# A change to a kernel

A Trainium2 kernel in Tile for eight cores. Each change is traced through the code before it is run; then its result is given, and at the end why.

## The inputs

From the reference program:

~~~python
kernel_name = 'mk_adj_preln_d4_adj_r2_e48ccd'
~~~

The reference program's inputs, by name, type and shape, before any split over the cores:

~~~text
x: bfloat16 [4096, 128]
adj: bfloat16 [4096, 4096]
L0_gnn_W_in: bfloat16 [128, 128]
L0_gnn_W_out: bfloat16 [128, 128]
L2_gnn_weight: bfloat16 [256, 128]
L3_gnn_W: bfloat16 [128, 128]
L3_gnn_b: bfloat16 [128]
~~~

## The kernel

This version passes the check below.

~~~python
from concourse import mybir
from concourse.masks import make_identity
BF = mybir.dt.bfloat16
F32 = mybir.dt.float32
ALU = mybir.AluOpType
ACT = mybir.ActivationFunctionType
CORES = ("core_a", "core_b", "hbm")
G = [list(range(8))]
EPS = 1e-5
def input_shard_spec():
    return {"x": (CORES, None), "adj": (CORES, None)}
def kernel(tc, ins, outs):
    nc = tc.nc
    x, adj, out = ins["x"], ins["adj"], outs[0]
    from contextlib import ExitStack
    with ExitStack() as ctx:
        sb = ctx.enter_context(tc.sbuf_pool(name="sb", bufs=1))
        wk = ctx.enter_context(tc.sbuf_pool(name="wk", bufs=3))
        ps = ctx.enter_context(tc.psum_pool(name="ps", bufs=1))
        A0 = [sb.tile([128, 512], BF, name=f"A0_{b}") for b in range(4)]
        A = [None] + [sb.tile([128, 4, 512], BF, name=f"A{s}") for s in range(1, 8)]
        AT = [sb.tile([128, 2, 512], BF, name=f"AT{j}") for j in range(14)]
        S7 = sb.tile([128, 16, 128], BF, name="S7")
        AT7 = sb.tile([128, 2, 512, 2], BF, name="BT")
        xs = sb.tile([128, 4, 128], BF, name="xs")
        wio = sb.tile([128, 256], BF, name="wio")
        wa = sb.tile([128, 128], BF, name="wa")
        wb = sb.tile([128, 128], BF, name="wb")
        w3 = sb.tile([128, 128], BF, name="w3")
        b3 = sb.tile([128, 2, 128], BF, name="b3")
        bb = sb.tile([128, 128], BF, name="bb")
        ones = sb.tile([128, 128], BF, name="ones")
        ftp = [sb.tile([128, 2, 128], BF, name=f"ftp{h}") for h in range(5)]
        ident = sb.tile([128, 128], BF, name="ident")
        ctx.enter_context(tc.manual_schedule(engines={mybir.EngineType.PE, mybir.EngineType.DVE, mybir.EngineType.Activation, mybir.EngineType.SP, mybir.EngineType.Pool}))
        nc.scalar.dma_start(out=wio[:, 0:128], in_=ins["L0_gnn_W_in"][:, :])
        nc.scalar.dma_start(out=wio[:, 128:256], in_=ins["L0_gnn_W_out"][:, :])
        nc.scalar.preload_act_table(ACT.Sqrt)
        make_identity(nc, ident[:])
        nc.sync.dma_start(out=xs[:], in_=x.rearrange("(p b) f -> p b f", b=4))
        av = adj.rearrange("(p b) j -> p b j", b=4)
        for b in range(4):
            nc.sync.dma_start(out=A0[b][:], in_=av[:, b, 0:512])
        for s in range(1, 8):
            nc.sync.dma_start(out=A[s][:], in_=av[:, :, s * 512:(s + 1) * 512])
        nc.sync.dma_start(out=S7[:], in_=adj.rearrange("(a g) (s k r) -> s k a g r", g=16, s=8, k=4)[7])
        nc.gpsimd.memset(b3[:], 0.0)
        nc.gpsimd.memset(ones[:], 1.0)
        for h in range(5):
            nc.gpsimd.memset(ftp[h][:], 0.0)
        warm = sb.tile([128, 512], BF, name="warm")
        nc.vector.memset(warm[:], 0.0)
        def bank(tag, bufs, shape=(128, 512), dt=F32):
            return ps.tile(list(shape), dt, name=tag, tag=tag, bufs=bufs)
        def keep_warm(n, cols=512):
            dump = bank("misc", 2)
            for _ in range(n):
                nc.tensor.matmul(dump[:, 0:cols], warm[:, 0:128], warm[:, 0:cols], start=True, stop=True)
        keep_warm(5)
        gall = sb.tile([128, 8, 516], BF, name="gall")
        rs0 = [sb.tile([128, 8, 258], BF, name=f"rs0_{h}") for h in range(2)]
        rs1 = [sb.tile([128, 8, 128], BF, name=f"rs1_{c}") for c in range(4)]
        h2a = [sb.tile([128, 8, 128], BF, name=f"h2a_{c}") for c in range(4)]
        h3a = [sb.tile([128, 8, 128], BF, name=f"h3a_{c}") for c in range(4)]
        x1a = [sb.tile([128, 8, 128], BF, name=f"x1a_{c}") for c in range(4)]
        fin = [sb.tile([128, 8, 256], BF, name=f"fin_{c}") for c in range(5)]
        bufs = [gall, *rs0, *rs1, *h2a, *h3a, *x1a, *fin]
        nsem = len(bufs)
        gi = sb.tile([128, 4, 129], BF, name="gi")
        go = sb.tile([128, 4, 129], BF, name="go")
        snd0 = [sb.tile([128, 8, 2, 129], BF, name=f"snd0_{h}") for h in range(2)]
        snd1 = [sb.tile([128, 8, 128], BF, name=f"snd1_{c}") for c in range(4)]
        h1 = [sb.tile([128, 128], BF, name=f"h1_{b}") for b in range(4)]
        h2 = [sb.tile([128, 128], BF, name=f"h2_{c}") for c in range(4)]
        h2T = [sb.tile([128, 128], BF, name=f"h2T_{c}") for c in range(4)]
        h3 = [sb.tile([128, 128], BF, name=f"h3_{c}") for c in range(4)]
        x1s = [sb.tile([128, 128], BF, name=f"x1s_{c}") for c in range(4)]
        xo = [sb.tile([128, 2, 128], BF, name=f"xo_{c}") for c in range(5)]
        xp = [sb.tile([128, 128], F32, name=f"xp_{b}") for b in range(4)]
        x1 = [sb.tile([128, 128], F32, name=f"x1_{b}") for b in range(4)]
        x2 = [sb.tile([128, 128], F32, name=f"x2_{b}") for b in range(4)]
        x3p = [sb.tile([128, 2, 128], F32, name=f"x3_{h}") for h in range(2)]
        x3 = [x3p[b // 2][:, b % 2, :] for b in range(4)]
        eps = sb.tile([128, 1], F32, name="eps")
        nc.vector.memset(eps[:], EPS)
        def layernorm_relu(dst, src):
            st = wk.tile([128, 6], F32, name="st", bufs=4)
            mv = wk.tile([128, 2], F32, name="mv", bufs=4)
            rstd = wk.tile([128, 1], F32, name="rstd", bufs=4)
            r = wk.tile([128, 128], F32, name="r", bufs=4)
            def variance():
                nc.vector.bn_aggr(mv[:], st[:])
                nc.scalar.activation(rstd[:], mv[:, 1:2], ACT.Sqrt, bias=eps[:])
            return [lambda: nc.vector.bn_stats(st[:], src),
                    variance,
                    lambda: nc.vector.tensor_scalar(r[:], src, mv[:, 0:1], 0.0, ALU.subtract, ALU.max),
                    lambda: nc.vector.reciprocal(rstd[:], rstd[:]),
                    lambda: nc.vector.tensor_scalar(dst, r[:], rstd[:], None, ALU.mult)]
        def weave(first, second=(), lag=0):
            first, second = list(first), list(second)
            for i in range(max(len(first), lag + len(second))):
                if i < len(first):
                    first[i]()
                if 0 <= i - lag < len(second):
                    second[i - lag]()
        h0 = sb.tile([128, 4, 128], BF, name="h0")
        h0T = sb.tile([128, 4, 128], BF, name="h0T")
        nc.vector.memset(gi[:, :, 128:129], 1.0)
        nc.vector.memset(go[:, :, 128:129], 1.0)
        st0 = wk.tile([128, 4, 6], F32, name="st0", bufs=1)
        mv0 = wk.tile([128, 4, 2], F32, name="mv0", bufs=1)
        rs = wk.tile([128, 4], F32, name="rs", bufs=1)
        nm = wk.tile([128, 2], F32, name="nm", bufs=1)
        r0 = wk.tile([128, 2, 128], F32, name="r0", bufs=1)
        for b in range(4):
            nc.vector.bn_stats(st0[:, b, :], xs[:, b, :])
        for b in range(4):
            nc.vector.bn_aggr(mv0[:, b, :], st0[:, b, :])
        nc.scalar.activation(rs[:], mv0[:, :, 1:2].rearrange("p b o -> p (b o)"), ACT.Sqrt, bias=eps[:])
        for b in range(2):
            nc.vector.tensor_scalar(r0[:, b, :], xs[:, b, :], mv0[:, b, 0:1], 0.0, ALU.subtract, ALU.max)
        nc.vector.reciprocal(rs[:], rs[:])
        nc.vector.scalar_tensor_tensor(nm[:], mv0[:, 2:4, 0:1].rearrange("p b o -> p (b o)"), -1.0, rs[:, 2:4], ALU.mult, ALU.mult)
        for b in range(2):
            nc.vector.tensor_scalar(h0[:, b, :], r0[:, b, :], rs[:, b:b + 1], None, ALU.mult)
        for b in range(2, 4):
            nc.scalar.activation(h0[:, b, :], xs[:, b, :], ACT.Relu, bias=nm[:, b - 2:b - 1], scale=rs[:, b:b + 1])
        def tile_of(s, bq, b):
            return A[s][:, b, bq:512:4] if s else A0[b][:, bq:512:4]
        def project(h):
            pt = bank("misc", 2, (128, 256), BF)
            for k in range(2):
                nc.tensor.transpose(pt[:, k * 128:(k + 1) * 128], h0[:, 2 * h + k, :], ident[:])
            nc.vector.tensor_copy(h0T[:, 2 * h:2 * h + 2, :], pt[:].rearrange("p (b f) -> p b f", b=2))
        def project2(h):
            pg = bank("med", 2)
            for k in range(2):
                nc.tensor.matmul(pg[:, k * 256:(k + 1) * 256], h0T[:, 2 * h + k, :], wio[:], start=True, stop=True)
            v = pg[:].rearrange("p (k w f) -> p k w f", k=2, w=2)
            nc.vector.tensor_copy(go[:, 2 * h:2 * h + 2, 0:128], v[:, :, 1, :])
            nc.scalar.copy(gi[:, 2 * h:2 * h + 2, 0:128], v[:, :, 0, :])
        with tc.collective(replica_groups=G, shared_outs=[t[:] for t in bufs], sems=nsem) as cc:
            sem = dict(zip([id(t) for t in bufs], cc.sems))
            def bcast(dst, src, part=slice(0, 128), **how):
                inc = cc.remote_dma_broadcast_einops(dst[part, :, :], src, remote_sem=sem[id(dst)], **how)
                cc.wait_inc(sem[id(dst)], inc, acquire=[dst[:]])
            AG = dict(repeat="R p f -> S p R f")
            A2A = dict(rearrange="R p S f -> S p R f")
            def partials(s, hb):
                pc = bank("med" if hb == 0 else "misc", 2, (128, 2, 129))
                for bb in range(2):
                    for b in range(4):
                        nc.tensor.matmul(pc[:, bb, :], tile_of(s, 2 * hb + bb, b), go[:, b, :], start=b == 0, stop=b == 3)
                if s == 7 and hb == 1:
                    nc.scalar.copy(snd0[hb][:, s, :, :], pc[:])
                else:
                    nc.vector.tensor_copy(snd0[hb][:, s, :, :], pc[:])
            def transposes(s, hb, eng):
                tp = bank("big", 4, (128, 2, 512), BF)
                for bb in range(2):
                    for b in range(4):
                        nc.tensor.transpose(tp[:, bb, b * 128:(b + 1) * 128], tile_of(s, 2 * hb + bb, b), ident[:])
                if eng == "v":
                    nc.vector.tensor_copy(AT[2 * s + hb][:], tp[:])
                else:
                    nc.scalar.copy(AT[2 * s + hb][:], tp[:])
            tp0 = [bank("big", 4, (128, 2, 512), BF) for _ in range(2)]
            for b in range(4):
                for bq in range(4):
                    nc.tensor.transpose(tp0[bq // 2][:, bq % 2, b * 128:(b + 1) * 128], tile_of(0, bq, b), ident[:])
            project(0)
            project(1)
            project2(0)
            project2(1)
            for hb in range(2):
                nc.scalar.copy(AT[hb][:], tp0[hb][:])
            transposes(1, 0, "s")
            transposes(1, 1, "s")
            bcast(gall, gi[:].rearrange("p b f -> p (b f)"), **AG)
            for s in range(8):
                if s > 3:
                    transposes(2 + (s - 4) // 2, s % 2, "s")
                for hb in range(2):
                    partials(s, hb)
            for hb in range(2):
                bcast(rs0[hb], snd0[hb][:].rearrange("p s b f -> p s (b f)"), **A2A)
            def at(j):
                return AT[j // 2][:, j % 2, :] if j < 28 else AT7[:, j // 2 - 14, :, j % 2]
            def transposes7(h):
                i = S7[:].rearrange("p g r -> p (g r)").bitcast(F32).rearrange("p (g c h) -> p h g c", g=16, h=2)[:, h]
                o = AT7[:, h].rearrange("p n w -> p (n w)").bitcast(F32).rearrange("p (b a k) -> p k b a", b=4, k=4)
                nc.vector.transpose(o, i)
            rsum = sb.tile([128, 4, 129], F32, name="rsum")
            d0 = sb.tile([128, 4], F32, name="d0")
            inv0 = sb.tile([128, 4], F32, name="inv0")
            inv1 = sb.tile([128, 4], F32, name="inv1")
            z = sb.tile([128, 4], F32, name="z")
            def l0_sum(h):
                t4 = wk.tile([128, 4, 258], BF, name="t4", bufs=2)
                t2 = wk.tile([128, 2, 258], BF, name="t2", bufs=2)
                return [lambda: nc.vector.tensor_add(t4[:], rs0[h][:, 0:4, :], rs0[h][:, 4:8, :]),
                        lambda: nc.vector.tensor_add(t2[:], t4[:, 0:2, :], t4[:, 2:4, :]),
                        lambda: nc.vector.tensor_add(rsum[:, 2 * h:2 * h + 2, :].rearrange("p b f -> p (b f)"), t2[:, 0, :], t2[:, 1, :])]
            def l1_degrees():
                degc = rsum[:, :, 128:129].rearrange("p b o -> p (b o)")
                nc.gpsimd.tensor_scalar(z[:], degc, 0.0, None, ALU.is_equal)
                nc.gpsimd.tensor_add(inv1[:], degc, z[:])
                nc.vector.reciprocal(inv1[:], inv1[:])
                nc.gpsimd.tensor_scalar(z[:], z[:], -1.0, 1.0, ALU.mult, ALU.add)
                nc.gpsimd.tensor_mul(inv1[:], inv1[:], z[:])
            for i in range(6):
                transposes(4 + i // 2, i % 2, "s" if i % 2 else "v")
                if i in (2, 4):
                    transposes7(i // 2 - 1)
            nc.scalar.dma_start(out=wa[:], in_=ins["L2_gnn_weight"][0:128, :])
            nc.scalar.dma_start(out=wb[:], in_=ins["L2_gnn_weight"][128:256, :])
            nc.scalar.dma_start(out=w3[:], in_=ins["L3_gnn_W"][:, :])
            nc.scalar.dma_start(out=b3[0:1, :, :], in_=ins["L3_gnn_b"][None, None, :].to_broadcast([1, 2, 128]))
            nc.scalar.dma_start(out=bb[:], in_=ins["L3_gnn_b"][None, :].to_broadcast([128, 128]))
            def l0_degrees(h):
                degc = rsum[:, 2 * h:2 * h + 2, 128:129].rearrange("p b o -> p (b o)")
                return [lambda: nc.vector.scalar_tensor_tensor(d0[:, 2 * h:2 * h + 2], degc, 0.0, degc, ALU.is_le, ALU.max),
                        lambda: nc.vector.reciprocal(inv0[:, 2 * h:2 * h + 2], d0[:, 2 * h:2 * h + 2])]
            def l0_x(b):
                nc.gpsimd.tensor_scalar(xp[b][:], rsum[:, b, 0:128], inv0[:, b:b + 1], None, ALU.mult)
                nc.gpsimd.tensor_add(xp[b][:], xp[b][:], xs[:, b, :])
            acc = []
            rd = [wk.tile([128, 1], F32, name="rd", bufs=4) for _ in range(4)]
            rd1 = [wk.tile([128, 1], F32, name="rd1", bufs=4) for _ in range(4)]
            for b in range(4):
                acc.append(bank("big", 4, (128, 129)) if b < 2 else bank("med", 2, (128, 129)))
                for j in range(32):
                    nc.tensor.matmul(acc[b][:], at(j)[:, b * 128:(b + 1) * 128], gall[:, j // 4, (j % 4) * 129:(j % 4 + 1) * 129],
                                     start=j == 0, stop=j == 31)
            def row_degree(b):
                deg = acc[b][:, 128:129]
                return [lambda: nc.vector.tensor_scalar(rd1[b][:], deg, 0.0, None, ALU.is_le),
                        lambda: nc.vector.scalar_tensor_tensor(rd[b][:], deg, 1.0, rd1[b][:], ALU.mult, ALU.max),
                        lambda: nc.vector.reciprocal(rd[b][:], rd[b][:])]
            def l0_chain(b):
                return [lambda: nc.vector.scalar_tensor_tensor(x1[b][:], acc[b][:, 0:128], rd[b][:], xp[b][:], ALU.mult, ALU.add),
                        *layernorm_relu(h1[b][:], x1[b][:])]
            x0 = [lambda: nc.vector.scalar_tensor_tensor(xp[0][:], rsum[:, 0, 0:128], inv0[:, 0:1], xs[:, 0, :], ALU.mult, ALU.add)]
            steps = {**{f"p{h}": l0_sum(h) for h in range(2)}, **{f"g{h}": l0_degrees(h) for h in range(2)}, "x0": x0,
                     **{f"r{b}": row_degree(b) for b in range(4)}, **{f"c{b}": l0_chain(b) for b in range(4)},
                     "x1": [lambda: l0_x(1)], "x2": [lambda: l0_x(2), lambda: l0_x(3)]}
            for k in ("p0 p0 p0 p1 g0 r0 g0 x1 r0 p1 r0 x0 p1 c0 g1 r1 c0 g1 x2 x2 r1 c0 r1 c0 c1 c0 c1 c0 c1 r2 c1 r2 c1 r2 c1 "
                      "c2 c2 c2 r3 c2 r3 c2 r3 c2 c3 c3 c3 c3 c3 c3").split():
                steps[k].pop(0)()
            l1_degrees()
            def l1_mm(pbs, c, b):
                for s in range(8):
                    nc.tensor.matmul(pbs[s // 4][:, s % 4 * 128:(s % 4 + 1) * 128], tile_of(s, c, b), h1[b][:],
                                     start=b == 0 and s % 4 == 0, stop=b == 3, skip_group_check=True)
            def l1_send(pbs, c):
                for hs in range(2):
                    dst = snd1[c][:, hs * 4:hs * 4 + 4, :]
                    src = pbs[hs][:].rearrange("p (s f) -> p s f", s=4)
                    if hs == 0 and c != 2:
                        nc.vector.tensor_copy(dst, src)
                    else:
                        nc.scalar.copy(dst, src)
                bcast(rs1[c], snd1[c][:], **A2A)
            def l1_sum(c):
                sm = bank("misc", 2, (128, 128))
                for r in range(8):
                    nc.tensor.matmul(sm[:], ident[:], rs1[c][:, r, :], start=r == 0, stop=r == 7)
                return [lambda: nc.vector.scalar_tensor_tensor(x2[c][:], sm[:], inv1[:, c:c + 1], x1[c][:], ALU.mult, ALU.add),
                        *layernorm_relu(h2[c][:], x2[c][:]),
                        lambda: bcast(h2a[c], h2[c][:], **AG)]
            def l1_sum_vector(c):
                u4 = wk.tile([128, 4, 128], BF, name="u4", bufs=1)
                u2 = wk.tile([128, 2, 128], BF, name="u2", bufs=1)
                u1 = wk.tile([128, 128], F32, name="u1", bufs=1)
                return [lambda: nc.vector.tensor_add(u4[:], rs1[c][:, 0:4, :], rs1[c][:, 4:8, :]),
                        lambda: nc.vector.tensor_add(u2[:], u4[:, 0:2, :], u4[:, 2:4, :]),
                        lambda: nc.vector.tensor_add(u1[:], u2[:, 0, :], u2[:, 1, :]),
                        lambda: nc.vector.scalar_tensor_tensor(x2[c][:], u1[:], inv1[:, c:c + 1], x1[c][:], ALU.mult, ALU.add),
                        *layernorm_relu(h2[c][:], x2[c][:]),
                        lambda: bcast(h2a[c], h2[c][:], **AG)]
            def l2_own(c):
                tr = bank("med", 2, (128, 128), BF)
                nc.tensor.transpose(tr[:], h2[c][:], ident[:])
                nc.scalar.copy(h2T[c][:], tr[:])
            ROWS = [(128, slice(0, 128), slice(b, b + 1)) for b in range(4)]
            class Pass:
                def __init__(self, src, pieces, evac):
                    self.pieces = pieces
                    self.F = [bank("big", 4, (128, bs.stop - bs.start, w)) for w, _, bs in pieces]
                    self.done = [0] * len(pieces)
                    self.src = src
                    self.evac = evac
                    self.ft = [None] * len(pieces)
                def run(self, i, *cs, part=range(8)):
                    w, rows, bs = self.pieces[i]
                    for c in cs:
                        for r in part:
                            j = 4 * r + c
                            rhs = at(j).rearrange("q (b p) -> q b p", b=4)[:, bs, rows]
                            nc.tensor.matmul(self.F[i][:], self.src[c][:, r, :], rhs,
                                             start=self.done[i] == 0, stop=self.done[i] == 31)
                            self.done[i] += 1
                    if self.done[i] == 32 and w < 128:
                        self.ft[i] = ftp[i]
                        if i == len(self.pieces) - 1:
                            nc.scalar.copy(self.ft[i][:, :, rows], self.F[i][:])
                        else:
                            nc.vector.tensor_copy(self.ft[i][:, :, rows], self.F[i][:])
                    elif self.done[i] == 32:
                        self.ft[i] = wk.tile([128, bs.stop - bs.start, w], BF, name=f"ft{w}_{bs.stop - bs.start}", bufs=4)
                        if self.evac == "s":
                            nc.scalar.copy(self.ft[i][:], self.F[i][:])
                        elif self.evac == "g":
                            nc.gpsimd.tensor_copy(self.ft[i][:], self.F[i][:])
                        else:
                            nc.vector.tensor_copy(self.ft[i][:], self.F[i][:])
            pbs = {c: [bank("big", 4) for _ in range(2)] for c in range(2)}
            for b in range(3):
                for c in range(2):
                    l1_mm(pbs[c], c, b)
            for c in range(2):
                l1_mm(pbs[c], c, 3)
                l1_send(pbs[c], c)
            pb2 = [bank("big", 4) for _ in range(2)]
            for b in range(4):
                l1_mm(pb2, 2, b)
            l1_send(pb2, 2)
            weave(l1_sum_vector(0))
            pb3 = [bank("big", 4) for _ in range(2)]
            for b in range(2):
                l1_mm(pb3, 3, b)
            sum1 = l1_sum(1)
            for b in range(2, 4):
                l1_mm(pb3, 3, b)
            l1_send(pb3, 3)
            sum2 = l1_sum(2)
            weave(sum1, sum2, 3)
            l2 = Pass(h2a, ROWS, "s")
            l2_pn = {}
            def l2_mm(b):
                l2_pn[b] = bank("med", 2, (128, 128))
                nc.tensor.matmul(l2_pn[b][:], h2T[b][:], wa[:], start=True, stop=False)
                nc.tensor.matmul(l2_pn[b][:], l2.ft[b][:, 0, :], wb[:], start=False, stop=True)
            def l2_post(b):
                return [lambda: nc.vector.tensor_add(x3[b], l2_pn[b][:], x2[b][:]),
                        *layernorm_relu(h3[b][:], x3[b]),
                        lambda: bcast(h3a[b], h3[b][:], **AG)]
            EARLY, LATE = range(6), range(6, 8)
            l2.run(0, 0)
            l2.run(1, 0)
            weave(l1_sum(3))
            l2.run(2, 0)
            l2_own(0)
            l2.run(3, 0)
            l2.run(0, 1)
            l2_own(1)
            l2.run(1, 1)
            l2.run(2, 1)
            l2_own(2)
            l2.run(3, 1)
            l2.run(0, 2)
            l2_own(3)
            l2.run(0, 3)
            l2.run(1, 2, part=EARLY)
            l2_mm(0)
            l2.run(1, 2, part=LATE)
            l2.run(1, 3)
            l2.run(2, 2, part=EARLY)
            l2_mm(1)
            post0, post1 = l2_post(0), l2_post(1)
            weave(post0, post1[:2], 4)
            l2.run(2, 2, part=LATE)
            l2.run(2, 3)
            weave(post1[2:])
            l2.run(3, 2, part=EARLY)
            l2_mm(2)
            l2.run(3, 2, part=LATE)
            l2.run(3, 3)
            l3 = Pass(h3a, ROWS, "v")
            l3.run(0, 0, part=EARLY)
            l2_mm(3)
            l3.run(0, 0, part=LATE)
            weave(l2_post(2), l2_post(3), 4)
            nc.scalar.preload_act_table(ACT.Silu)
            def l3_mm(pn, ft, bias):
                if bias:
                    nc.tensor.matmul(pn, ones[:], b3[:, 0, :], start=True, stop=False)
                nc.tensor.matmul(pn, ft, w3[:], start=not bias, stop=True)
            def l3a_out(b):
                pn = bank("med", 2, (128, 128))
                l3_mm(pn[:], l3.ft[b][:, 0, :], b == 3)
                pre = pn
                if b < 3:
                    pre = wk.tile([128, 128], F32, name="pre")
                    nc.vector.tensor_add(pre[:], pn[:], bb[:])
                nc.scalar.activation(x1s[b][:], pre[:], ACT.Silu)
                bcast(x1a[b], x1s[b][:], **AG)
            l3.run(1, 0)
            l3.run(0, 1)
            l3.run(1, 1)
            l3.run(2, 0, 1)
            l3.run(0, 2)
            l3.run(1, 2)
            l3.run(0, 3)
            l3.run(1, 3)
            l3a_out(0)
            l3.run(2, 2)
            l3a_out(1)
            l3.run(2, 3)
            l3.run(3, 0)
            l3a_out(2)
            l3.run(3, 1, 2, 3)
            cuts = [(0, 0, 64), (0, 64, 128), (2, 0, 64), (2, 64, 96), (2, 96, 128)]
            l4 = Pass(x1a, [(hi - lo, slice(lo, hi), slice(b, b + 2)) for b, lo, hi in cuts], "v")
            x3b = sb.tile([128, 2, 128], BF, name="x3b")
            nc.gpsimd.tensor_copy(x3b[:], x3p[1][:])
            l4.run(0, 0)
            l3a_out(3)
            def l3b_bias():
                pn = bank("med", 2, (128, 2, 128))
                nc.tensor.matmul(pn[:], ones[:], b3[:], start=True, stop=False, skip_group_check=True)
                return pn
            def l3b_out(i):
                w, rows, bs = l4.pieces[i]
                pn = l4_pn[bs.start // 2]
                last = i == len(cuts) - 1
                sl = wk.tile([128, 2, 128], BF if last else F32, name="sl_last" if last else "sl")
                res = x3b if last else x3p[bs.start // 2]
                for k in range(2):
                    nc.tensor.matmul(pn[:, k, :], l4.ft[i][:, k, :], w3[:], start=False, stop=True, skip_group_check=True)
                nc.scalar.activation(sl[rows, :, :], pn[rows, :, :], ACT.Silu)
                nc.vector.tensor_add(xo[i][rows, :, :], sl[rows, :, :], res[rows, :, :])
                bcast(fin[i], xo[i][rows, :, :].rearrange("p k f -> p (k f)"), part=rows, **AG)
            def store(i, queue=nc.sync):
                w, rows, bs = l4.pieces[i]
                queue.dma_start(out=out.rearrange("(r p b) f -> p r b f", r=8, b=4)[rows, :, bs, :],
                                  in_=fin[i][rows, :, :].rearrange("p r (b f) -> p r b f", b=2))
            l4.run(1, 0)
            l4_pn = [l3b_bias() for _ in range(2)]
            for c in range(1, 3):
                for i in range(2):
                    l4.run(i, c)
            l4.run(0, 3)
            l4.run(1, 3)
            l4.run(2, 0)
            l3b_out(0)
            store(0)
            l4.run(2, 1)
            l3b_out(1)
            store(1)
            l4.run(2, 2, 3)
            l4.run(3, 0)
            l4.run(3, 1)
            l3b_out(2)
            l4.run(3, 2, 3)
            l4.run(4, 0)
            l4.run(4, 1)
            l3b_out(3)
            store(3)
            l4.run(4, 2, 3)
            l3b_out(4)
            store(2, nc.scalar)
            store(4)
~~~

## The check

Each version is built for the chip and then run in the instruction-level simulator with its race detector on. The run must end, and the outputs must be finite and agree with the reference within bounds. A version can fail by a data race, a semaphore race, a deadlock, NaN or inf, wrong values, a read of memory that it has not written, or a refusal by the build. The simulator fills memory that was never written with NaN and refuses most reads of bytes that still belong to an earlier tile. Tile gives a tile its slot at its first write; tiles of one tag take their slots in the order in which the code first writes them, while other ready work may be reordered; a deadlock over slots is found when the kernel is built. The race detector takes semaphore waits and drains, with what follows from them, as order. Queue order serves between TensorE's matmuls and transposes, except in the row-tile case below; on another engine it does not order a compute instruction's write after an earlier compute instruction's read, whatever the distance. It also counts as data races, when nothing orders them, two engines on one PSUM bank and 32-partition quadrant, reads included; two matmuls from different row tiles of one tiling mode into one bank and quadrant; and two Pool instructions in which different Q7 cores both read or both write the same 16 partitions, the cores being counted from each operand's start partition. A wait on an engine's compute instruction covers its earlier compute instructions. Most reads of SBUF or PSUM bytes last written under another tensor's name are refused, padding included.

## Change 1, to the kernel above

~~~diff
--- before.py
+++ after.py
@@ -19,9 +19,10 @@
         ps = ctx.enter_context(tc.psum_pool(name="ps", bufs=1))
         A0 = [sb.tile([128, 512], BF, name=f"A0_{b}") for b in range(4)]
         A = [None] + [sb.tile([128, 4, 512], BF, name=f"A{s}") for s in range(1, 8)]
-        AT = [sb.tile([128, 2, 512], BF, name=f"AT{j}") for j in range(14)]
-        S7 = sb.tile([128, 16, 128], BF, name="S7")
-        AT7 = sb.tile([128, 2, 512, 2], BF, name="BT")
+        AT = [sb.tile([128, 2, 512], BF, name=f"AT{j}") for j in range(12)]
+        AT6 = sb.tile([128, 4, 256], BF, name="CT6")
+        SW = {(s, b): sb.tile([128, 4, 128], BF, name=f"SW{s}_{b}") for s, b in ((7, 0), (7, 1), (7, 2), (7, 3), (6, 2), (6, 3))}
+        BT = {7: sb.tile([128, 2, 512, 2], BF, name="BT7"), 6: sb.tile([128, 2, 256, 2], BF, name="BT6")}
         xs = sb.tile([128, 4, 128], BF, name="xs")
         wio = sb.tile([128, 256], BF, name="wio")
         wa = sb.tile([128, 128], BF, name="wa")
@@ -43,7 +44,8 @@
             nc.sync.dma_start(out=A0[b][:], in_=av[:, b, 0:512])
         for s in range(1, 8):
             nc.sync.dma_start(out=A[s][:], in_=av[:, :, s * 512:(s + 1) * 512])
-        nc.sync.dma_start(out=S7[:], in_=adj.rearrange("(a g) (s k r) -> s k a g r", g=16, s=8, k=4)[7])
+        def load_sw(s, b):
+            nc.scalar.dma_start(out=SW[s, b][:], in_=adj.rearrange("(a k2 b) (s k r) -> s b k a k2 r", k2=4, b=4, s=8, k=4)[s, b])
         nc.gpsimd.memset(b3[:], 0.0)
         nc.gpsimd.memset(ones[:], 1.0)
         for h in range(5):
@@ -176,20 +178,38 @@
                 nc.scalar.copy(AT[hb][:], tp0[hb][:])
             transposes(1, 0, "s")
             transposes(1, 1, "s")
+            load_sw(7, 0)
+            load_sw(7, 1)
             bcast(gall, gi[:].rearrange("p b f -> p (b f)"), **AG)
             for s in range(8):
                 if s > 3:
                     transposes(2 + (s - 4) // 2, s % 2, "s")
                 for hb in range(2):
                     partials(s, hb)
+            for sb_ in ((7, 2), (7, 3), (6, 2), (6, 3)):
+                load_sw(*sb_)
             for hb in range(2):
                 bcast(rs0[hb], snd0[hb][:].rearrange("p s b f -> p s (b f)"), **A2A)
-            def at(j):
-                return AT[j // 2][:, j % 2, :] if j < 28 else AT7[:, j // 2 - 14, :, j % 2]
-            def transposes7(h):
-                i = S7[:].rearrange("p g r -> p (g r)").bitcast(F32).rearrange("p (g c h) -> p h g c", g=16, h=2)[:, h]
-                o = AT7[:, h].rearrange("p n w -> p (n w)").bitcast(F32).rearrange("p (b a k) -> p k b a", b=4, k=4)
-                nc.vector.transpose(o, i)
+            def at(j, bs):
+                if j >= 28 or j >= 24 and bs.start >= 2:
+                    first = 0 if j >= 28 else 256
+                    v = BT[j // 4][:, j % 4 // 2, bs.start * 128 - first:bs.stop * 128 - first, j % 2]
+                elif j >= 24:
+                    v = AT6[:, j % 4, bs.start * 128:bs.stop * 128]
+                else:
+                    v = AT[j // 2][:, j % 2, bs.start * 128:bs.stop * 128]
+                return v.rearrange("q (b p) -> q b p", p=128)
+            def transposes_v(s, b):
+                lo = b * 128 - (0 if s == 7 else 256)
+                i = SW[s, b][:].rearrange("p g r -> p (g r)").bitcast(F32).rearrange("p (k c h) -> p h k c", k=4, h=2)
+                o = BT[s][:].rearrange("p h n w -> p (h n w)").bitcast(F32).rearrange("p (h n) -> p h n", h=2)[:, :, lo:lo + 128]
+                nc.vector.transpose(o.rearrange("p h (a k) -> p h k a", k=4), i)
+            def transposes6():
+                tp = bank("big", 4, (128, 4, 256), BF)
+                for bq in range(4):
+                    for b in range(2):
+                        nc.tensor.transpose(tp[:, bq, b * 128:(b + 1) * 128], tile_of(6, bq, b), ident[:])
+                nc.scalar.copy(AT6[:], tp[:])
             rsum = sb.tile([128, 4, 129], F32, name="rsum")
             d0 = sb.tile([128, 4], F32, name="d0")
             inv0 = sb.tile([128, 4], F32, name="inv0")
@@ -208,10 +228,9 @@
                 nc.vector.reciprocal(inv1[:], inv1[:])
                 nc.gpsimd.tensor_scalar(z[:], z[:], -1.0, 1.0, ALU.mult, ALU.add)
                 nc.gpsimd.tensor_mul(inv1[:], inv1[:], z[:])
-            for i in range(6):
+            for i in range(4):
                 transposes(4 + i // 2, i % 2, "s" if i % 2 else "v")
-                if i in (2, 4):
-                    transposes7(i // 2 - 1)
+            transposes6()
             nc.scalar.dma_start(out=wa[:], in_=ins["L2_gnn_weight"][0:128, :])
             nc.scalar.dma_start(out=wb[:], in_=ins["L2_gnn_weight"][128:256, :])
             nc.scalar.dma_start(out=w3[:], in_=ins["L3_gnn_W"][:, :])
@@ -228,9 +247,10 @@
             rd = [wk.tile([128, 1], F32, name="rd", bufs=4) for _ in range(4)]
             rd1 = [wk.tile([128, 1], F32, name="rd1", bufs=4) for _ in range(4)]
             for b in range(4):
-                acc.append(bank("big", 4, (128, 129)) if b < 2 else bank("med", 2, (128, 129)))
-                for j in range(32):
-                    nc.tensor.matmul(acc[b][:], at(j)[:, b * 128:(b + 1) * 128], gall[:, j // 4, (j % 4) * 129:(j % 4 + 1) * 129],
+                acc.append(bank("med" if b < 2 else "misc", 2, (128, 129)))
+            def accumulate(b, lo, hi):
+                for j in range(lo, hi):
+                    nc.tensor.matmul(acc[b][:], at(j, slice(b, b + 1))[:, 0, :], gall[:, j // 4, (j % 4) * 129:(j % 4 + 1) * 129],
                                      start=j == 0, stop=j == 31)
             def row_degree(b):
                 deg = acc[b][:, 128:129]
@@ -243,9 +263,10 @@
             x0 = [lambda: nc.vector.scalar_tensor_tensor(xp[0][:], rsum[:, 0, 0:128], inv0[:, 0:1], xs[:, 0, :], ALU.mult, ALU.add)]
             steps = {**{f"p{h}": l0_sum(h) for h in range(2)}, **{f"g{h}": l0_degrees(h) for h in range(2)}, "x0": x0,
                      **{f"r{b}": row_degree(b) for b in range(4)}, **{f"c{b}": l0_chain(b) for b in range(4)},
+                     "t": [lambda k=k: transposes_v(*k) for k in SW], "a": [lambda v=v: accumulate(*v) for v in ((0, 0, 32), (1, 0, 32), (2, 0, 24), (3, 0, 24), (2, 24, 32), (3, 24, 32))],
                      "x1": [lambda: l0_x(1)], "x2": [lambda: l0_x(2), lambda: l0_x(3)]}
-            for k in ("p0 p0 p0 p1 g0 r0 g0 x1 r0 p1 r0 x0 p1 c0 g1 r1 c0 g1 x2 x2 r1 c0 r1 c0 c1 c0 c1 c0 c1 r2 c1 r2 c1 r2 c1 "
-                      "c2 c2 c2 r3 c2 r3 c2 r3 c2 c3 c3 c3 c3 c3 c3").split():
+            for k in ("t t a a a a p0 p0 p0 p1 g0 r0 g0 x1 r0 p1 r0 x0 p1 c0 g1 r1 c0 g1 x2 x2 r1 c0 r1 c0 t c1 c0 c1 t c0 c1 c1 t c1 t c1 a a "
+                      "r2 r2 r2 c2 r3 c2 r3 c2 r3 c2 c3 c2 c3 c2 c3 c3 c3 c3").split():
                 steps[k].pop(0)()
             l1_degrees()
             def l1_mm(pbs, c, b):
@@ -296,7 +317,7 @@
                     for c in cs:
                         for r in part:
                             j = 4 * r + c
-                            rhs = at(j).rearrange("q (b p) -> q b p", b=4)[:, bs, rows]
+                            rhs = at(j, bs)[:, :, rows]
                             nc.tensor.matmul(self.F[i][:], self.src[c][:, r, :], rhs,
                                              start=self.done[i] == 0, stop=self.done[i] == 31)
                             self.done[i] += 1
~~~

### Trace

1. Hunks in order.
 - Tiles: `AT` shrinks to 12. `S7` and `AT7` go. New are `AT6` [128,4,256], six `SW` [128,4,128], `BT[7]` [128,2,512,2] and `BT[6]` [128,2,256,2].
 - The sync load of `S7` becomes `load_sw(s, b)` on the scalar queue.
 - `load_sw` is called twice before the `gall` broadcast and four times after the partials. `at` takes `bs`. `transposes7` becomes `transposes_v` (DVE) and `transposes6` (PE, tag `big`, then a scalar copy).
 - The late transpose loop runs 4 trips, followed by `transposes6()`.
 - `acc` moves from `big`/`med` to `med`/`misc`; its matmuls become `accumulate(b, lo, hi)`.
 - `steps` gains "t" and "a", and the order string changes.
 - `Pass.run` uses `at(j, bs)[:, :, rows]`.

2. Space. Before: 14×2048 + 4096 + 4096 = 36864 B. After: 12×2048 + 2048 + 6×1024 + 4096 + 2048 = 38912 B, a growth of 2 KiB. In rounded KiB the long-lived pool holds: A0/A 32, transposed adjacency 38, small constants and `warm` 7, `gall` 8.1, `rs0` 8.1, rs1/h2a/h3a/x1a 32, `fin` 20, `gi`/`go` 2, `snd0` 8.1, `snd1` 8, bf16 per-block tiles 5, `xo` 2.5, fp32 x tiles 8, h0/h0T 2, rsum and x3b 2.5. That is about 183. `wk` adds about 18 and small padded tiles about 1. Near 202 KiB against roughly 208 usable, it fits. PSUM tags remain big 4 + med 2 + misc 2 = 8 banks; `transposes6` uses 4×256×2 = 2048 B, exactly one bank.

3. Does `load_sw` place the right rows? Each core's `adj` is [512,4096]. "(a k2 b)" with k2=4, b=4 gives a=32, row 16a+4·k2+b. "(s k r)" gives r=128, column 512s+128k+r. After `[s, b]` the source is [4,32,4,128] into [128,4,128], so partition = 32k+a. The replaced load also put [4,32,16,128] into [128,16,128], and a and k2 have nested strides (16 and 4 rows). The last run is contiguous at 256 B. Element counts agree: 65536 each.

4. Does the DVE transpose put elements where `at` reads them? The wanted layout, from `tile_of`, is partition q, column b·128+p holding adj[4p+b, 512s+4q+bq]. Input: 512 bf16 become 256 fp32, split (k c h) = 4×32×2, so i[32kk+a, h, k, c] is the pair of columns 128kk+4c+2h+{0,1} of row 16a+4k+b. Output, transposed within 32×32 blocks: partition 32kk+c, column lo+4a+k, plane h. With q=32kk+c, 4q+2h+w matches; with p=4a+k, 4p+b=16a+4k+b matches. First trip (7,0): lo=0. Middle trip (7,3): lo=384. Last trip (6,3): lo=384−256=128, within 256. The layout is right.

5. Is that operand legal? Both views are [128,2,4,32], three free dimensions; input steps are 64 for k, 2 for c and 1 for h, in fp32. The replaced output already had three free dimensions, and the Trainium skill's SBUF page describes an operand as one start address with a 4-D set of step/count pairs, which holds three. Input and output both start at partition 0, and bases are multiples of 4 B. All eight 32-element blocks agree in flattened order on the two sides.

6. `at` by cases. j=28, bs=(0,1): BT[7][:,0,0:128,0]. j=31, bs=(3,4): BT[7][:,1,384:512,1]. j=26, bs=(2,4): BT[6][:,1,0:256,0]. j=25, bs=(0,2): AT6[:,1,0:256]. No piece spans b=1 and b=2: `ROWS` has single blocks and `cuts` uses 0..2 or 2..4. For j<24, `AT[j // 2]` reaches index 11. Writers of `AT`: slabs 0 and 1 early, 2 and 3 within the partials loop, 4 and 5 from the 4-trip loop. `transposes6` writes `AT6[q, bq, b*128+p]` from slab 6, b=0,1, as read. Every index has a writer.

7. Is anything read before it is written? `SW` keys run (7,0),(7,1),(7,2),(7,3),(6,2),(6,3). The string begins "t t a a a a": the first two transposes precede accumulate (0,0,32) and (1,0,32), which need BT[7] columns 0..255 and `AT6`, already issued. Next, (2,0,24) and (3,0,24) touch only `AT`. Then come four more "t" before "a a", which need BT[7] 256..511 and all of BT[6]. Each `SW` load is issued earlier in the code than its transpose, so Tile's tracking supplies the waits. Written bytes cover each read.

8. Do the step lists exhaust correctly? Counts in the string: t 6, a 6, p0 3, p1 3, g0 2, g1 2, r0..r3 3 each, c0..c3 6 each, x0 1, x1 1, x2 2. Each list has that length. "r2" follows the last "a". c2 starts after three r2, and c3 starts after three r3. g1 follows the third p1, and both x2 follow both g1. `x0` follows both g0. No pop hits an empty list, and no statistic is used early.

9. Split accumulation. acc2 has start at j=0, then trips 0..23, later 24..31 with stop at 31. acc2 and acc3 are separate `misc` tiles, hence separate banks, so neither `first_mm` clears the other's bits; the PSUM page of the Trainium skill limits the clearing to the bank written. Nothing else takes `misc` in between: the next use is `sm` in `l1_sum`, first written after the accumulates. The second parts therefore add to the earlier sums.

10. Could slots or queues form a cycle? acc0/acc1 take `med` after the partials for s=6,7 with hb=0, which are evacuated by DVE copies issued earlier. acc2/acc3 take `misc` after partials hb=1, evacuated by DVE (s=6) and scalar (s=7), also earlier. `transposes6` takes `big` after earlier copies. On PE, "a a" waits on DVE transposes, which sit behind c0/c1 work needing only acc0/acc1, done earlier on PE, and behind rs0 data. DVE r2 waits on PE "a a", whose inputs lie ahead of r2 on DVE. `l1_mm` comes later, and its four `big` banks free from transpose copies. All edges point backward in program order.

11. Races. No Pool instruction is added. The scalar copy of `AT6` and DVE writes of `BT` hit separate tiles. Later BT[7] writes (7,2),(7,3) cover other columns than acc0/acc1 read; even coarse tracking would only make them wait on earlier matmuls. DVE reads acc0/acc1 in `med` while PE writes `misc`: different banks. `SW` tiles are each written once, so no buffer is reused. The moved scalar DMAs wait on no tile's earlier user.

12. Weighing. The riskiest new access is the fp32-viewed `transposes_v` write into `BT`, read strided by `at`; the `lo` formula and the order "t t a a" close it for blocks 0 and 1, and the four "t" before "a a" for blocks 2 and 3. A small residue remains in builder limits on the three-free-dimension transpose input. No fault was found, so the forecast is that the version passes.

Verdict before the run: it passes the check (chance of passing: 88 in 100).

### Result

The version passed the check.

## Why change 1 passed

A near version deadlocked:

~~~text
concourse.bass_interp.DeadlockException: Deadlock detected!
Tile AT6_126 (needed by I-611, InstTensorCopy from kernel.py::212) is waiting for a slot of tag 'AT6' (without tag= or offset=, a tile's tag is its name) of pool 'sb' (bufs=1); all of that tag's slots are held by AT6_120.
If the tiles on a line above must be live at the same time, raise bufs= for their tag or give some of them another tag.
Core 0, ins I-612, InstDMACopy from kernel.py::234 deadlocked waiting for instruction I-611, InstTensorCopy from kernel.py::212 to start in instruction I-612
[cut]
~~~

From that version to this one:

~~~diff
--- before.py
+++ after.py
@@ -21,5 +21,5 @@
         A = [None] + [sb.tile([128, 4, 512], BF, name=f"A{s}") for s in range(1, 8)]
         AT = [sb.tile([128, 2, 512], BF, name=f"AT{j}") for j in range(12)]
-        AT6 = sb.tile([128, 4, 256], BF, name="AT6")
+        AT6 = sb.tile([128, 4, 256], BF, name="CT6")
         SW = {(s, b): sb.tile([128, 4, 128], BF, name=f"SW{s}_{b}") for s, b in ((7, 0), (7, 1), (7, 2), (7, 3), (6, 2), (6, 3))}
         BT = {7: sb.tile([128, 2, 512, 2], BF, name="BT7"), 6: sb.tile([128, 2, 256, 2], BF, name="BT6")}
@@ -249,5 +249,5 @@
             for b in range(4):
                 acc.append(bank("med" if b < 2 else "misc", 2, (128, 129)))
-            for b, lo, hi in ((0, 0, 32), (1, 0, 32), (2, 0, 24), (3, 0, 24), (2, 24, 32), (3, 24, 32)):
+            def accumulate(b, lo, hi):
                 for j in range(lo, hi):
                     nc.tensor.matmul(acc[b][:], at(j, slice(b, b + 1))[:, 0, :], gall[:, j // 4, (j % 4) * 129:(j % 4 + 1) * 129],
@@ -264,7 +264,7 @@
             steps = {**{f"p{h}": l0_sum(h) for h in range(2)}, **{f"g{h}": l0_degrees(h) for h in range(2)}, "x0": x0,
                      **{f"r{b}": row_degree(b) for b in range(4)}, **{f"c{b}": l0_chain(b) for b in range(4)},
-                     "t": [lambda k=k: transposes_v(*k) for k in SW],
+                     "t": [lambda k=k: transposes_v(*k) for k in SW], "a": [lambda v=v: accumulate(*v) for v in ((0, 0, 32), (1, 0, 32), (2, 0, 24), (3, 0, 24), (2, 24, 32), (3, 24, 32))],
                      "x1": [lambda: l0_x(1)], "x2": [lambda: l0_x(2), lambda: l0_x(3)]}
-            for k in ("t t p0 p0 p0 p1 g0 r0 g0 x1 r0 p1 r0 x0 p1 c0 g1 r1 c0 g1 x2 x2 r1 c0 r1 c0 t c1 c0 c1 t c0 c1 c1 t c1 t c1 "
+            for k in ("t t a a a a p0 p0 p0 p1 g0 r0 g0 x1 r0 p1 r0 x0 p1 c0 g1 r1 c0 g1 x2 x2 r1 c0 r1 c0 t c1 c0 c1 t c0 c1 c1 t c1 t c1 a a "
                       "r2 r2 r2 c2 r3 c2 r3 c2 r3 c2 c3 c2 c3 c2 c3 c3 c3 c3").split():
                 steps[k].pop(0)()
~~~

The break that the message reports is a name. Both versions keep `AT = [sb.tile([128, 2, 512], BF, name=f"AT{j}") for j in range(12)]`, so j = 6 creates a tile called `AT6` in pool `sb`, opened with `bufs=1`. The near version gave that name to the new [128, 4, 256] tile too.

The rule comes from the message: "without tag= or offset=, a tile's tag is its name". Two tiles then shared one slot. `AT6_126`, needed by I-611 (an `InstTensorCopy` from line 212, which by the hunk's line numbers is `nc.scalar.copy(AT6[:], tp[:])`), waited for the slot held by `AT6_120`, the list's j = 6 entry, the only other tile of that name. `at` still reads `AT[6]` for j = 12 and 13 in later passes, long after that copy, so in program order the slot could not come free. The build stops here, so nothing reaches a chip.

Here `name="CT6"` gives the tile its own slot. The other new names, `SW{s}_{b}`, `BT7` and `BT6`, match no other tile name in `sb`.

The other order that must hold is write before read. "t t a a a a" issues the (7,0) and (7,1) transposes before the full accumulates of blocks 0 and 1. Four more "t" precede the final "a a", which finish blocks 2 and 3. The message reports only the slot deadlock; a run of that version with only its name changed is not shown.

The trace in hindsight. Steps 7 and 9 carry most of the forecast: the transposes precede each accumulate that reads them, and the split sums for blocks 2 and 3 keep separate banks. Recounts agree: 36864 B to 38912 B, six "t", six "a", `lo` = 128 for (6,3).

The gap is the tag check. Step 2 sums bytes and PSUM tags, and step 10 looks for slot cycles in `med`, `misc` and `big`; neither compares the new `sb` names with `f"AT{j}"`, the one place the near version is shown to fail. The pass settles step 12's doubt about builder limits on the transpose input, for the build and simulator alone.

To carry over. When a change adds a named tile to a `bufs=1` pool beside a list named by an f-string, expand every generated name and check that the new one repeats none while both tiles are live.
